# First hand-synchronised version of the gated cross-attention and sign-FFN block, pipelined over batch pairs on all five engines

A Trainium2 kernel in raw Bass, reviewed for correctness before it was run.

## The reference

~~~python
import numpy as np
import jax
import jax.numpy as jnp
def _softmax(x, axis=-1):
    return jax.nn.softmax(x, axis=axis)
def _gelu(x):
    return jax.nn.gelu(x, approximate=True)
def _silu(x):
    return jax.nn.silu(x)
def _sigmoid(x):
    return jax.nn.sigmoid(x)
def _layernorm(x, axis=-1, eps=1e-05):
    m = jnp.mean(x, axis=axis, keepdims=True)
    v = jnp.var(x, axis=axis, keepdims=True)
    return (x - m) / jnp.sqrt(v + eps)
def _scatter_add(tgt, idx, src, axis=0):
    return tgt.at[idx].add(src)
def _segment_sum(src, seg, n):
    return jax.ops.segment_sum(src, seg, n)
kernel_name = 'mk_flamingo_gated_d1_seqx_r8_8cf8cb'
def setup_inputs(seed: int=0):
    np.random.seed(seed)
    _w = jnp.asarray
    def _rec_inputs():
        import jax
        import jax.numpy as jnp
        _rk = jax.random.key(seed)
        x = -0.0003929 + 0.9999 * jax.random.normal(jax.random.fold_in(_rk, 1), (32, 64, 512), jnp.float32)
        _lenS = 64 - jax.random.randint(jax.random.fold_in(_rk, 7), (32,), 0, max(1, 64 // 4) + 1, jnp.int32)
        _lenS2 = 64 - jax.random.randint(jax.random.fold_in(_rk, 8), (32,), 0, max(1, 64 // 4) + 1, jnp.int32)
        _ctx_1024P = jax.random.normal(jax.random.fold_in(_rk, 11), (32, 16, 128), jnp.float32)
        _ctx_1024c = jax.random.dirichlet(jax.random.fold_in(_rk, 511), 0.3 * jnp.ones((16,), jnp.float32), (32, 64))
        _ctx_1024t = jnp.einsum('bsk,bkd->bsd', _ctx_1024c, _ctx_1024P)
        _ctx_1024t = _ctx_1024t * jax.lax.rsqrt(jnp.mean(jnp.square(_ctx_1024t)) + 1e-12) * 0.953939
        ctx_1024 = -1.39393e-06 + 0.999914 * (_ctx_1024t + 0.3 * jax.random.normal(jax.random.fold_in(_rk, 611), (32, 64, 128), jnp.float32))
        _g = jax.random.normal(jax.random.fold_in(_rk, 9001), (2, 1), jnp.float32)
        _g = jnp.sign(_g) * jnp.maximum(jnp.abs(_g), 1.0) + (_g == 0) * 1.0
        g_xattn = _g[0]
        g_ffn = _g[1]
        return (x, ctx_1024, g_xattn, g_ffn)
    x, ctx_1024, g_xattn, g_ffn = _rec_inputs()
    def _L0_xattn_setup():
        import jax, jax.numpy as jnp
        import numpy as np
        import math
        DIM_V = 64
        key = jax.random.key(seed)
        k1, k2, k3, k4, k5, k6 = jax.random.split(key, 6)
        B, C, N, M = (8, DIM_V, 512, 128)
        pcd_up = jax.random.normal(k1, (B, C, N), dtype=jnp.float32)
        pcd_down = jax.random.normal(k2, (B, C, M), dtype=jnp.float32)
        s = 1.0 / math.sqrt(C)
        Wq = jax.random.normal(k3, (C, C), dtype=jnp.float32) * s
        Wk = jax.random.normal(k4, (C, C), dtype=jnp.float32) * s
        Wv = jax.random.normal(k5, (C, C), dtype=jnp.float32) * s
        Wskip = jax.random.normal(k6, (C, C), dtype=jnp.float32) * s
        return {'pcd_up': pcd_up, 'pcd_down': pcd_down, 'Wq': Wq, 'Wk': Wk, 'Wv': Wv, 'Wskip': Wskip}
    _L0_xattn_all = _L0_xattn_setup()
    _L0_xattn_in = {k: v for k, v in _L0_xattn_all.items() if k in ('Wq', 'Wk', 'Wv', 'Wskip')}
    del _L0_xattn_all
    def _L0_ffn_setup():
        import jax, jax.numpy as jnp
        import numpy as np
        import math
        IN_DIM = 512
        FEATURES = 512
        BATCH, SEQ = (8, 256)
        key = jax.random.key(seed)
        kx, kk = jax.random.split(key)
        x = jax.random.normal(kx, (BATCH, SEQ, IN_DIM), dtype=jnp.float32)
        kernel = jax.random.randint(kk, (IN_DIM, FEATURES), 0, 2) > 0
        scale = jnp.asarray(1.0 / math.sqrt(IN_DIM), dtype=jnp.float32)
        return {'x': x, 'kernel': kernel, 'scale': scale}
    _L0_ffn_all = _L0_ffn_setup()
    _L0_ffn_in = {k: v for k, v in _L0_ffn_all.items() if k in ('kernel', 'scale')}
    del _L0_ffn_all
    return {'x': x, 'ctx_1024': ctx_1024, 'g_xattn': g_xattn, 'g_ffn': g_ffn, 'L0_xattn_Wq': _L0_xattn_in['Wq'], 'L0_xattn_Wk': _L0_xattn_in['Wk'], 'L0_xattn_Wv': _L0_xattn_in['Wv'], 'L0_xattn_Wskip': _L0_xattn_in['Wskip'], 'L0_ffn_kernel': _L0_ffn_in['kernel'], 'L0_ffn_scale': _L0_ffn_in['scale']}
def reference(x, ctx_1024, g_xattn, g_ffn, L0_xattn_Wq, L0_xattn_Wk, L0_xattn_Wv, L0_xattn_Wskip, L0_ffn_kernel, L0_ffn_scale):
    import jax
    import jax.numpy as jnp
    def _L0_xattn_ref(pcd_up, pcd_down, Wq, Wk, Wv, Wskip):
        import jax, jax.numpy as jnp
        import numpy as np
        import math
        DIM_V = 64
        q = jnp.einsum('oc,bcn->bon', Wq, pcd_up)
        k = jnp.einsum('oc,bcm->bom', Wk, pcd_down)
        v = jnp.einsum('oc,bcm->bom', Wv, pcd_down)
        C = q.shape[1]
        scale = jnp.sqrt(jnp.asarray(C, dtype=q.dtype))
        energy = jnp.einsum('bcn,bcm->bnm', q, k) / scale
        attention = jax.nn.softmax(energy, axis=-1)
        x = jnp.einsum('bnm,bcm->bcn', attention, v)
        skip = jnp.einsum('oc,bcn->bon', Wskip, pcd_up)
        return skip + x
    def _L0_ffn_ref(x, kernel, scale):
        import jax, jax.numpy as jnp
        import numpy as np
        import math
        IN_DIM = 512
        FEATURES = 512
        BATCH, SEQ = (8, 256)
        w = kernel.astype(x.dtype) * 2.0 - 1.0
        return scale * jnp.einsum('bsi,if->bsf', x, w)
    x = x + jnp.tanh(g_xattn[0]) * _L0_xattn_ref(_layernorm(x, axis=-1), ctx_1024, L0_xattn_Wq, L0_xattn_Wk, L0_xattn_Wv, L0_xattn_Wskip)
    x = x + jnp.tanh(g_ffn[0]) * _L0_ffn_ref(_layernorm(x, axis=-1), L0_ffn_kernel, L0_ffn_scale)
    return x
_drawn_inputs = setup_inputs
def setup_inputs(seed=0):
    import zlib
    import numpy as np
    out = dict(_drawn_inputs(seed))
    spreads = {}
    factors = {}
    for name, (base, spread) in spreads.items():
        noise = np.random.default_rng([zlib.crc32(name.encode()), seed]).standard_normal(out[name].shape)
        drawn = base * np.exp(spread * noise) if base else spread * noise
        out[name] = jnp.asarray(drawn.astype(out[name].dtype))
    for name, factor in factors.items():
        out[name] = (out[name] * factor).astype(out[name].dtype)
    return out
~~~

## The kernel

A first version; none has passed the check yet.

The kernel packs two batches of 64 channels into 128 partitions and runs 16 such pairs through layernorm, cross-attention with a skip path, a gated residual, a second layernorm and a ±1 feed-forward product. `Wk`/`Wq` are folded into one score matrix, and `tanh(g_xattn)` is folded into the value and skip weights. The normalised FFN input is split into fp16 high and low parts so that fp16 matmuls keep nearly fp32 accuracy. Each engine runs its own software pipeline, with first and last steps peeled around a `Fori`, and all ordering is done with explicit counting semaphores.

~~~python
from contextlib import ExitStack
import concourse.bass as bass
from concourse import mybir
F32 = mybir.dt.float32
F16 = mybir.dt.float16
U8 = mybir.dt.uint8
ALU = mybir.AluOpType
ACT = mybir.ActivationFunctionType
AX_X = mybir.AxisListType.X
P = 128
EPS = 1e-5
def live(count):
    return not isinstance(count, int) or count > 0
def flamingo_gated_block(nc, x, ctx, g_xattn, g_ffn, Wq, Wk, Wv, Wskip, signs, scale, out):
    B, C, N = x.shape
    M = ctx.shape[2]
    PAIRS = B * C // P
    NT = N // P
    assert 2 * C == P and M == P and N == 4 * P and PAIRS % 2 == 0 and PAIRS >= 8
    x_pairs = x.rearrange("(t b) c n -> (b c) t n", b=2)
    ctx_pairs = ctx.rearrange("(t b) c m -> (b c) t m", b=2)
    out_pairs = out.rearrange("(t b) c n -> (b c) t n", b=2)
    halves = [slice(0, C), slice(C, 2 * C)]
    with ExitStack() as stack:
        def sbuf(name, shape, dtype=F32):
            return stack.enter_context(nc.sbuf_tensor(name, shape, dtype))
        def bank(name, shape):
            return stack.enter_context(nc.psum_tensor(name, shape, F32))
        def sem(name):
            return stack.enter_context(nc.semaphore(name))
        ident = sbuf("ident", [P, P])
        minus_half = sbuf("minus_half", [P, 2])
        wq_sb = sbuf("wq_sb", [C, C])
        wk_sb = sbuf("wk_sb", [C, C])
        wskip_twice = sbuf("wskip_twice", [C, 2, C])
        wv_twice = sbuf("wv_twice", [C, 2, C])
        gates = sbuf("gates", [P, 4])
        tanh_gates = sbuf("tanh_gates", [P, 2])
        ffn_gain = sbuf("ffn_gain", [P, 1])
        signs_raw = sbuf("signs_raw", [P, NT, N], U8)
        signs_sb = sbuf("signs_sb", [P, NT, N], F16)
        score_w = sbuf("score_w", [P, P])
        skip_w = sbuf("skip_w", [P, P])
        value_w = sbuf("value_w", [P, P])
        x_all = sbuf("x_all", [P, PAIRS, N])
        ctx_in = sbuf("ctx_in", [P, 2, M])
        keys_values = sbuf("keys_values", [P, 2, 2, P])
        up = sbuf("up", [P, 2, N])
        x1 = sbuf("x1", [P, 2, N])
        minus_max = sbuf("minus_max", [P, 2, NT])
        sums = sbuf("sums", [P, 2, NT])
        inv_sums = sbuf("inv_sums", [P, 2, NT])
        probs = sbuf("probs", [P, 2, NT, M])
        probs_t = sbuf("probs_t", [P, 2, N])
        moments = sbuf("moments", [P, 2, 6])
        mean_var = sbuf("mean_var", [P, 2, 2])
        var_eps = sbuf("var_eps", [P, 2])
        minus_mean = sbuf("minus_mean", [P, 2])
        rstd = sbuf("rstd", [P, 2])
        shift = sbuf("shift", [P, 2])
        x1_normed = sbuf("x1_normed", [P, NT, P])
        turned_hi = sbuf("turned_hi", [P, NT, P], F16)
        turned_lo = sbuf("turned_lo", [P, NT, P], F16)
        ps_scores = [bank(f"ps_scores{b}", [P, NT, M]) for b in range(2)]
        ps_probs_t = [bank(f"ps_probs_t{b}", [P, N]) for b in range(2)]
        ps_attn = bank("ps_attn", [P, N])
        ps_turned = bank("ps_turned", [P, NT, P])
        ps_ffn = bank("ps_ffn", [P, N])
        ps_kv = bank("ps_kv", [P, 4, P])
        w_loaded = sem("w_loaded")
        gates_loaded = sem("gates_loaded")
        signs_loaded = sem("signs_loaded")
        x_loaded = [sem(f"x_loaded{k}") for k in range(2)]
        ctx_loaded = [sem(f"ctx_loaded{k}") for k in range(2)]
        stored = sem("stored")
        consts_set = sem("consts_set")
        ident_ready = sem("ident_ready")
        tanh_ready = sem("tanh_ready")
        gain_ready = sem("gain_ready")
        w_products = sem("w_products")
        w_ready = sem("w_ready")
        signs_ready = sem("signs_ready")
        kv_made = sem("kv_made")
        attn_made = sem("attn_made")
        ffn_made = sem("ffn_made")
        x1_turned = sem("x1_turned")
        kv_ready = sem("kv_ready")
        up_ready = sem("up_ready")
        hi_ready = sem("hi_ready")
        probs_t0_ready = sem("probs_t0_ready")
        probs_t1_ready = sem("probs_t1_ready")
        lo_ready = sem("lo_ready")
        x_measured = sem("x_measured")
        x1_ready = sem("x1_ready")
        x1_measured = sem("x1_measured")
        out_ready = sem("out_ready")
        x1_normed_ready = sem("x1_normed_ready")
        scores_made = sem("scores_made")
        max_ready = sem("max_ready")
        exp_ready = sem("exp_ready")
        inv_ready = sem("inv_ready")
        probs_ready = sem("probs_ready")
        probs_turned = sem("probs_turned")
        aggregated = sem("aggregated")
        stats_ready = sem("stats_ready")
        rstd_made = sem("rstd_made")
        norm_ready = sem("norm_ready")
        moments_seen = sem("moments_seen")
        norm_seen = sem("norm_seen")
        block = stack.enter_context(nc.Block())
        def norms_in(t):
            if isinstance(t, int):
                return slice(0 if t + 1 < PAIRS else 1, 2 if t >= 1 else 1)
            return slice(0, 2)
        @block.sync
        def _(sp):
            def load(t, par):
                if live(t - 1):
                    sp.wait_ge(x_measured, t - 1)
                sp.dma_start(x_all[:, t, :], x_pairs[:, t, :]).then_inc(x_loaded[par], 16)
                if live(t - 1):
                    sp.wait_ge(kv_made, t - 1)
                sp.dma_start(ctx_in[:, par, :], ctx_pairs[:, t, :]).then_inc(ctx_loaded[par], 16)
            def store(t):
                sp.wait_ge(out_ready, t + 1)
                sp.dma_start(out_pairs[:, t, :], x_all[:, t, :]).then_inc(stored, 16)
            load(0, 0)
            sp.dma_start(wk_sb[:, :], Wk).then_inc(w_loaded, 16)
            sp.dma_start(wq_sb[:, :], Wq).then_inc(w_loaded, 16)
            for b in range(2):
                sp.dma_start(wv_twice[:, b, :], Wv).then_inc(w_loaded, 16)
                sp.dma_start(wskip_twice[:, b, :], Wskip).then_inc(w_loaded, 16)
            load(1, 1)
            sp.dma_start(signs_raw[:, :, :], signs.rearrange("(k p) f -> p k f", p=P)).then_inc(signs_loaded, 16)
            for t in range(0, 2):
                load(t + 2, t % 2)
            with sp.Fori(2, PAIRS - 3, 2) as t:
                for par in range(2):
                    load(t + par + 2, par)
                    store(t + par - 2)
            for t in range(PAIRS - 4, PAIRS):
                store(t)
            sp.wait_ge(stored, 16 * PAIRS)
        @block.tensor
        def _(pe):
            def kv(t, par):
                pe.wait_ge(ctx_loaded[par], 16 * (t // 2 + 1) if isinstance(t, int) else (t - par) * 8 + 16)
                if live(t):
                    pe.wait_ge(kv_ready, t)
                pe.matmul(ps_kv[:, 0, :], score_w[:, :], ctx_in[:, par, :], start=True, stop=True)
                pe.matmul(ps_kv[:, 1, :], ctx_in[:, par, :], value_w[:, :], start=True, stop=True).then_inc(kv_made, 1)
            def scores(t, par):
                pe.wait_ge(up_ready, t + 1)
                pe.wait_ge(kv_ready, t + 1)
                for b, half in enumerate(halves):
                    if live(2 * t + b - 1):
                        pe.wait_ge(exp_ready, 2 * t + b - 1)
                    for j in range(NT):
                        mm = pe.matmul(ps_scores[b][:, j, :], up[half, par, j * P:(j + 1) * P],
                                       keys_values[half, par, 0, :], start=True, stop=True)
                    mm.then_inc(scores_made, 1)
            def values(t, par):
                pe.wait_ge(probs_t0_ready, t + 1)
                pe.wait_ge(probs_t1_ready, t + 1)
                for b, half in enumerate(halves):
                    mm = pe.matmul(ps_attn[half, :], keys_values[:, par, 1, half], probs_t[:, b, :],
                                   start=False, stop=True, skip_group_check=True)
                mm.then_inc(attn_made, 1)
            def ffn(t):
                pe.wait_ge(hi_ready, t + 1)
                pe.wait_ge(lo_ready, t + 1)
                if live(t):
                    pe.wait_ge(out_ready, t)
                for part in (turned_hi, turned_lo):
                    for k in range(NT):
                        mm = pe.matmul(ps_ffn[:, :], part[:, k, :], signs_sb[:, k, :],
                                       start=part is turned_hi and k == 0, stop=part is turned_lo and k == NT - 1)
                mm.then_inc(ffn_made, 1)
            def skip(t, par):
                if live(t):
                    pe.wait_ge(x1_ready, t)
                pe.matmul(ps_attn[:, :], skip_w[:, :], up[:, par, :], start=True, stop=False, skip_group_check=True)
            def turn_probs(t):
                for b in range(2):
                    pe.wait_ge(probs_ready, 2 * t + b + 1)
                    for j in range(NT):
                        mm = pe.transpose(ps_probs_t[b][:, j * P:(j + 1) * P], probs[:, b, j, :], ident[:, :])
                    mm.then_inc(probs_turned, 1)
            def turn_x1(t):
                pe.wait_ge(x1_normed_ready, t + 1)
                for k in range(NT):
                    mm = pe.transpose(ps_turned[:, k, :], x1_normed[:, k, :], ident[:, :])
                mm.then_inc(x1_turned, 1)
            def step(t, par, peeled=True):
                now = not peeled or 0 <= t < PAIRS
                before = not peeled or 1 <= t <= PAIRS
                if now:
                    scores(t, par)
                if not peeled or t + 1 < PAIRS:
                    kv(t + 1, 1 - par)
                if before:
                    values(t - 1, 1 - par)
                if not peeled or t >= 2:
                    ffn(t - 2)
                if now:
                    skip(t, par)
                    turn_probs(t)
                if before:
                    turn_x1(t - 1)
            pe.wait_ge(w_loaded, 16 * 6)
            for b, half in enumerate(halves):
                pe.matmul(ps_scores[0][half, 0, half], wk_sb[:, :], wq_sb[:, :], start=True, stop=True)
            pe.wait_ge(ident_ready, 2)
            pe.transpose(ps_scores[0][:, 1, 0:C], wskip_twice[:, :, :].rearrange("o b c -> o (b c)"), ident[0:C, 0:C])
            pe.transpose(ps_scores[0][:, 2, 0:C], wv_twice[:, :, :].rearrange("o b c -> o (b c)"),
                         ident[0:C, 0:C]).then_inc(w_products, 1)
            pe.wait_ge(w_ready, 1)
            kv(0, 0)
            for t in range(0, 2):
                step(t, t % 2)
            pe.wait_ge(signs_ready, 1)
            step(2, 0)
            with pe.Fori(3, PAIRS - 2, 2) as t:
                for odd in range(2):
                    step(t + odd, (1 + odd) % 2, peeled=False)
            for t in range(PAIRS - 1, PAIRS + 2):
                step(t, t % 2)
        @block.scalar
        def _(act):
            def head(t):
                act.wait_ge(x1_turned, t + 1)
                if live(t):
                    act.wait_ge(ffn_made, t)
                nc.scalar.activation(turned_hi[:, :, :], ps_turned[:, :, :], ACT.Copy).then_inc(hi_ready, 1)
            def exponentials(t, b):
                act.wait_ge(max_ready, 2 * t + b + 1)
                if live(2 * t + b - 1):
                    act.wait_ge(probs_turned, 2 * t + b - 1)
                for j in range(NT):
                    last = nc.scalar.activation(probs[:, b, j, :], ps_scores[b][:, j, :], ACT.Exp,
                                                bias=minus_max[:, b, j:j + 1], accum_out=sums[:, b, j:j + 1])
                last.then_inc(exp_ready, 1)
            def copy_kv(t, par):
                act.wait_ge(kv_made, t + 1)
                if live(t - 1):
                    act.wait_ge(attn_made, t - 1)
                nc.scalar.activation(keys_values[:, par, :, :], ps_kv[:, 0:2, :], ACT.Copy).then_inc(kv_ready, 1)
            def normalize(t, par):
                act.wait_ge(norm_ready, t + 1)
                nc.scalar.activation(up[:, par, :], x_all[:, t, :], ACT.Identity, bias=shift[:, 0:1],
                                     scale=rstd[:, 0:1]).then_inc(up_ready, 1)
            def step(t, par, peeled=True):
                if not peeled or t >= 2:
                    head(t - 2)
                if not peeled or 0 <= t < PAIRS:
                    exponentials(t, 0)
                    exponentials(t, 1)
                if not peeled or t + 1 < PAIRS:
                    copy_kv(t + 1, 1 - par)
                    normalize(t + 1, 1 - par)
                if not peeled or 0 <= t < PAIRS:
                    act.wait_ge(probs_turned, 2 * t + 1)
                    if live(t):
                        act.wait_ge(attn_made, t)
                    nc.scalar.activation(probs_t[:, 0, :], ps_probs_t[0][:, :], ACT.Copy).then_inc(probs_t0_ready, 1)
            act.dma_start(gates[:, 0:1], g_xattn[None, :].broadcast_to([P, 1])).then_inc(gates_loaded, 16)
            act.dma_start(gates[:, 1:2], g_ffn[None, :].broadcast_to([P, 1])).then_inc(gates_loaded, 16)
            act.dma_start(gates[:, 2:3], scale[None, :].broadcast_to([P, 1])).then_inc(gates_loaded, 16)
            act.wait_ge(gates_loaded, 48)
            nc.scalar.activation(tanh_gates[:, :], gates[:, 0:2], ACT.Tanh).then_inc(tanh_ready, 1)
            for t in range(-1, 3):
                step(t, t % 2)
            with act.Fori(3, PAIRS - 2, 2) as t:
                for odd in range(2):
                    step(t + odd, (1 + odd) % 2, peeled=False)
            for t in range(PAIRS - 1, PAIRS + 2):
                step(t, t % 2)
        @block.vector
        def _(dve):
            def rest(t):
                dve.wait_ge(hi_ready, t + 1)
                nc.vector.tensor_tensor(turned_lo[:, :, :], ps_turned[:, :, :], turned_hi[:, :, :],
                                        ALU.subtract).then_inc(lo_ready, 1)
            def maxima(t, b):
                dve.wait_ge(scores_made, 2 * t + b + 1)
                nc.vector.tensor_reduce(minus_max[:, b, :], ps_scores[b][:, :, :], AX_X, ALU.max,
                                        negate=True).then_inc(max_ready, 1)
            def measure_x(t, par):
                dve.wait_ge(x_loaded[par], 16 * (t // 2 + 1) if isinstance(t, int) else (t - par) * 8 + 16)
                nc.vector.bn_stats(moments[:, 0, :], x_all[:, t, :]).then_inc(x_measured, 1)
            def residual(t, par):
                dve.wait_ge(attn_made, t + 1)
                nc.vector.tensor_tensor(x1[:, par, :], ps_attn[:, :], x_all[:, t, :], ALU.add).then_inc(x1_ready, 1)
                dve.wait_ge(x1_ready, t + 1)
                nc.vector.bn_stats(moments[:, 1, :], x1[:, par, :]).then_inc(x1_measured, 1)
            def statistics(t):
                cols = norms_in(t)
                if cols.start == 0:
                    dve.wait_ge(x_measured, t + 2)
                if cols.stop == 2:
                    dve.wait_ge(x1_measured, t)
                dve.sem_inc(moments_seen, 1)
                if cols.start == 0:
                    last = nc.vector.bn_aggr(mean_var[:, 0, :], moments[:, 0, :])
                if cols.stop == 2:
                    last = nc.vector.bn_aggr(mean_var[:, 1, :], moments[:, 1, :])
                last.then_inc(aggregated, 1)
                dve.wait_ge(aggregated, t + 2)
                nc.vector.tensor_scalar(minus_mean[:, cols], mean_var[:, cols, 0], -1.0, None, ALU.mult)
                nc.vector.tensor_scalar(var_eps[:, cols], mean_var[:, cols, 1], EPS, None,
                                        ALU.add).then_inc(stats_ready, 1)
            def invert(t, b):
                dve.wait_ge(exp_ready, 2 * t + b + 1)
                nc.vector.reciprocal(inv_sums[:, b, :], sums[:, b, :]).then_inc(inv_ready, 1)
            def result(t, par):
                dve.wait_ge(ffn_made, t + 1)
                nc.vector.scalar_tensor_tensor(out=x_all[:, t, :], in0=ps_ffn[:, :], scalar=ffn_gain[:, 0:1],
                                               in1=x1[:, par, :], op0=ALU.mult, op1=ALU.add).then_inc(out_ready, 1)
            def step(t, par, peeled=True):
                now = not peeled or 0 <= t < PAIRS
                late = not peeled or t >= 2
                if late:
                    rest(t - 2)
                if now:
                    maxima(t, 0)
                    maxima(t, 1)
                if not peeled or t + 1 < PAIRS:
                    measure_x(t + 1, 1 - par)
                if not peeled or 1 <= t <= PAIRS:
                    residual(t - 1, 1 - par)
                if not peeled or t <= PAIRS:
                    statistics(t)
                if now:
                    invert(t, 0)
                if late:
                    result(t - 2, par)
                if now:
                    invert(t, 1)
                    dve.wait_ge(probs_turned, 2 * t + 2)
                    if live(t):
                        dve.wait_ge(attn_made, t)
                    nc.vector.tensor_copy(probs_t[:, 1, :], ps_probs_t[1][:, :]).then_inc(probs_t1_ready, 1)
            nc.vector.memset(minus_half[:, :], -0.5).then_inc(consts_set, 1)
            for w in (score_w, skip_w, value_w):
                nc.vector.memset(w[:, :], 0.0).then_inc(consts_set, 1)
            step(-1, 1)
            dve.wait_ge(tanh_ready, 1)
            nc.vector.tensor_tensor(ffn_gain[:, :], tanh_gates[:, 1:2], gates[:, 2:3], ALU.mult).then_inc(gain_ready, 1)
            dve.wait_ge(w_products, 1)
            dve.wait_ge(consts_set, 4)
            for half in halves:
                nc.vector.tensor_scalar(score_w[half, half], ps_scores[0][half, 0, half], float(C) ** -0.5, None,
                                        ALU.mult)
                nc.vector.tensor_scalar(skip_w[half, half], ps_scores[0][half, 1, 0:C], tanh_gates[half, 0:1], None,
                                        ALU.mult)
                last = nc.vector.tensor_scalar(value_w[half, half], ps_scores[0][half, 2, 0:C],
                                               tanh_gates[half, 0:1], None, ALU.mult)
            last.then_inc(w_ready, 1)
            dve.wait_ge(gain_ready, 1)
            for t in range(0, 3):
                step(t, t % 2)
            with dve.Fori(3, PAIRS - 2, 2) as t:
                for odd in range(2):
                    step(t + odd, (1 + odd) % 2, peeled=False)
            for t in range(PAIRS - 1, PAIRS + 2):
                step(t, t % 2)
        @block.gpsimd
        def _(pool):
            def norm_factors(t):
                cols = norms_in(t)
                pool.wait_ge(stats_ready, t + 2)
                nc.gpsimd.tensor_tensor(rstd[:, cols], var_eps[:, cols], minus_half[:, cols],
                                        ALU.pow).then_inc(rstd_made, 1)
                pool.wait_ge(rstd_made, t + 2)
                nc.gpsimd.tensor_tensor(shift[:, cols], minus_mean[:, cols], rstd[:, cols],
                                        ALU.mult).then_inc(norm_ready, 1)
            def normalize_x1(t, par):
                pool.wait_ge(norm_ready, t + 3)
                if live(t):
                    pool.wait_ge(x1_turned, t)
                pool.sem_inc(norm_seen, 1)
                nc.gpsimd.tensor_scalar(x1_normed[:, :, :].rearrange("p k n -> p (k n)"), x1[:, par, :],
                                        rstd[:, 1:2], shift[:, 1:2], ALU.mult, ALU.add).then_inc(x1_normed_ready, 1)
            def divide(t, b):
                pool.wait_ge(inv_ready, 2 * t + b + 1)
                nc.gpsimd.tensor_tensor(probs[:, b, :, :], probs[:, b, :, :],
                                        inv_sums[:, b, :, None].broadcast_to([P, NT, M]),
                                        ALU.mult).then_inc(probs_ready, 1)
            def step(t, par, peeled=True):
                now = not peeled or 0 <= t < PAIRS
                if now:
                    divide(t, 0)
                if not peeled or t <= PAIRS:
                    norm_factors(t)
                if not peeled or 1 <= t <= PAIRS:
                    normalize_x1(t - 1, 1 - par)
                if now:
                    divide(t, 1)
            nc.gpsimd.memset(ident[:, :], 0.0).then_inc(ident_ready, 1)
            pool.wait_ge(ident_ready, 1)
            nc.gpsimd.affine_select(out=ident[:, :], in_=ident[:, :], compare_op=ALU.not_equal, fill=1.0, base=0,
                                    pattern=[[-1, P]], channel_multiplier=1).then_inc(ident_ready, 1)
            pool.wait_ge(consts_set, 1)
            step(-1, 1)
            pool.wait_ge(signs_loaded, 16)
            for k in range(NT):
                last = nc.gpsimd.tensor_scalar(signs_sb[:, k, :], signs_raw[:, k, :], 2.0, -1.0, ALU.mult, ALU.add)
            last.then_inc(signs_ready, 1)
            for t in range(0, 3):
                step(t, t % 2)
            with pool.Fori(3, PAIRS - 2, 2) as t:
                for odd in range(2):
                    step(t + odd, (1 + odd) % 2, peeled=False)
            for t in range(PAIRS - 1, PAIRS + 2):
                step(t, t % 2)
_INS = ["x", "ctx_1024", "g_xattn", "g_ffn", "L0_xattn_Wq", "L0_xattn_Wk", "L0_xattn_Wv", "L0_xattn_Wskip",
        "L0_ffn_kernel", "L0_ffn_scale"]
def kernel(**inputs):
    import numpy as np
    import concourse.bacc as bacc
    from concourse.bass_utils import run_bass_kernel_spmd as run
    nc = bacc.Bacc("TRN2", target_bir_lowering=False, num_devices=1)
    arrays, args = {}, []
    for name in _INS:
        a = np.ascontiguousarray(inputs[name])
        arrays[f"in_{name}"] = a
        args.append(nc.dram_tensor(f"in_{name}", a.shape, mybir.dt.from_np(a.dtype), kind="ExternalInput").ap())
    shape = inputs["x"].shape
    args.append(nc.dram_tensor("out", shape, F32, kind="ExternalOutput").ap())
    flamingo_gated_block(nc, *args)
    return run(nc, [arrays], core_ids=[0]).results[0]["out"]
~~~

## The check

The check is the build for the chip, then a run in the instruction-level simulator with its race detector on. The run must end, and the outputs must be finite and agree with the reference within bounds. The ways it can end:

A. it passes
B. a data race: two accesses to the same memory (SBUF, PSUM or DRAM) that nothing orders, a PSUM bank conflict among them
C. a semaphore race: a wait that different increments can meet, or an increment or clear that is not ordered with a wait and can change what the wait sees
D. deadlock or hang: instructions wait on each other for ever, whether the build finds the cycle, the simulator stops, or the run times out
E. NaN or inf turns up in an output or on the way
F. wrong values: finite, but they differ from the reference by more than the check allows
G. a read of memory that was never written or still holds another tile's data, or an access out of bounds
H. the build refuses the kernel: no space, an operand or instruction that the hardware rules do not allow, or a check of the builder such as low-precision accumulation
I. the chip stops the program with an error

## The review, before the run

The shapes give PAIRS = 16 and NT = 4. The compute `Fori` covers steps 3..14 and the peeled steps cover -1 or 0..2 and 15..17. SP loads 4..15 and stores 0..11 in its loop, then stores 12..15. The final wait, `16 * PAIRS`, matches 16 stores.

**Normalisation scalars (highest risk).** `minus_mean`, `var_eps`, `rstd` and `shift` are single-buffered and have no direct release wait.
- DVE `statistics(t+1)` follows `maxima(t+1)`, which needs `scores(t+1)`. That needs `up_ready` t+2, hence ACT `normalize(t+1)`, hence `norm_ready` t+2. Pool has therefore read `var_eps` and `minus_mean`, and ACT has read column 0 of `rstd` and `shift`, before either pair is rewritten.
- Step 16 has no maxima. There `residual(15)` waits `attn_made` 16, which needs `probs_t1_ready` 16, which needs `divide(15,1)`. Pool issues that divide after `norm_factors(15)`. This closes.
- `norms_in` gives columns 0:1 at t = -1 and 0, 0:2 at 1..14, and 1:2 at 15 and 16. No unwritten column is read.

**Same-engine reads after writes.**
- DVE waits on `x_measured`, `x1_measured`, `aggregated`, `x1_ready`, `gain_ready` and `consts_set`.
- Pool waits on `ident_ready`, `rstd_made` and `norm_ready`.
- `moments_seen` and `norm_seen` are never waited on, so they are harmless.

**PSUM.** Eight tensors of 2 KiB fill eight banks.
- `ps_scores[b]`: PE waits `exp_ready` 2t+b-1, and exp follows max, so DVE, ACT and PE take turns.
- `ps_attn`: `skip(t)` opens with start=True and `values(t)` adds one step later. `skip(t)` first waits `x1_ready` t. Nothing else writes that bank in between.
- `ps_turned`: `rest` waits `hi_ready`, so ACT and DVE do not read together. `ffn(t-2)` waits on both parts before `turn_x1(t-1)` overwrites the bank.
- `ps_ffn` is released by `out_ready`, and `ps_kv` by `kv_ready`.
- `ps_probs_t[b]`: the next transpose needs `divide(t+1,b)`, which follows the ACT or DVE evacuation in that engine's order.
- Start flags clear bits and not data, as the Trainium skill's "PSUM — Partial Sum Buffer" states. Four start=True writes in one bank are therefore fine when none accumulates.

**SBUF reuse.**
- `up[par]`: `normalize(t+1)` follows `exponentials(t)`, hence `scores(t)`, hence `skip(t-1)`.
- `keys_values`: `copy_kv(t+1)` waits `attn_made` t.
- `probs`: exp waits `probs_turned`. `sums` and `inv_sums` are ordered through max and exp.
- `turned_hi` waits `ffn_made`, and `turned_lo` inherits that through `hi_ready`.
- `x1[par]` is rewritten in DVE step t+2, after `rest(t-1)` in step t+1 has waited `hi_ready` t, and after `result(t-1)` in step t+1: `residual(t+1)` waits `attn_made` t+2, which needs `probs_t1_ready` t+2, and DVE raises that on a copy issued after `result(t-1)`.

**Semaphores.** `load(t+2)` on the same `x_loaded`/`ctx_loaded` parity waits `x_measured` t+1 and `kv_made` t+1, so one load is in flight per semaphore. `(t - par) * 8 + 16` gives 48 for t = 4 and for t = 5, which is correct. `w_loaded` (96) and `gates_loaded` (48) are waited only at their full totals.

**Deadlock.** Within step t the order is head/rest, scores, max, kv, values, residual, statistics, exp/invert, ffn, result, the second divide, transposes. Every wait points to an earlier item or to step t-1. `store(1)` needs step 3, which needs pair 4, and pair 4 is already loaded.

**Algebra.** `wk.T @ wq` with `float(C) ** -0.5` gives the energies. The value, skip and FFN layouts match the reference. The hi/lo split loses about 2^-22, and the signs are exact in fp16.

**Operands.** No DVE instruction has two PSUM inputs. Pool touches SBUF only. Matmul operands share start partitions, and outputs start at 0 or 64. `ascontiguousarray` makes the 0-d `scale` one-dimensional.

**Least trust.** Inside the pipeline it is the scalar chain. Outside it is the build: the bool `L0_ffn_kernel` must become a `U8` DRAM tensor, because an SP DMA cannot cast. `ALU.pow` on Pool and the register-valued waits must also be accepted. No line shown refutes these.

A 0.63, B 0.08, C 0.03, D 0.04, E 0.02, F 0.04, G 0.03, H 0.12, I 0.01

Forecast: A.

## The result

The version passed the check.

## Why

The run passed, so nothing above isolates one line as decisive. What follows is read from the code. The variants described as breaking were not run.

**Norm scalars.** `minus_mean`, `var_eps`, `rstd` and `shift` exist once and are rewritten every step. Up to step 15, `statistics(t+1)` comes after `maxima(t+1)` on DVE. That needs `scores(t+1)`, which waits `pe.wait_ge(up_ready, t + 1)` with its own t one higher, so ACT's `normalize(t+1)` and Pool's `norm_factors(t)` are finished. Column 1 of `rstd` and `shift` is read by Pool in `normalize_x1(t-1)`. From step 2 on, DVE issues `rest(t-1)` before `statistics(t+1)`, and `rest` waits `hi_ready` t. That needs `x1_turned` t, hence `x1_normed_ready` t, so the old column has been read.

`norms_in` keeps the ends right. A plain `slice(0, 2)` at t = 15 would make DVE wait `x_measured` 17, while `measure_x` runs only 16 times, and the kernel would hang. The same slice at t = 0 would aggregate `moments[:, 1, :]` before its first write.

**`ps_attn`.** `skip(t)` opens the bank with `start=True, stop=False`. One step later `values(t)` adds with `start=False`. Only these two functions write the bank, and `skip` covers all 128 partitions and 512 columns. With `start=True` in `values`, the skip sum would be overwritten. Without `pe.wait_ge(x1_ready, t)`, PE could write the bank while `residual(t-1)` still reads it, because `ffn(t-2)` in between does not wait for that read.

**`ps_turned`.** ACT reads it in `head`. DVE reads it in `rest` only after `dve.wait_ge(hi_ready, t + 1)`. PE overwrites it in `turn_x1(t-1)`, after `ffn(t-2)` has waited for both `hi_ready` and `lo_ready`. Had `rest` waited only for `x1_turned`, two engines could have read one bank together and `turned_hi` could have been read early.

**`ps_probs_t`.** `values(t-1)` waits `probs_t0_ready` and `probs_t1_ready` before `turn_probs(t)` follows on PE, so both banks have been copied out.

**Order on PE and DVE.** On PE, `ffn(t-2)` stands before `turn_probs(t)`. On DVE, `result(t-2)` stands before `invert(t, 1)`. With `ffn` placed after `turn_probs`, PE would wait `probs_ready` 2t+2. That needs `divide(t,1)`, hence `invert(t,1)`, which DVE reaches only after `result(t-2)` has seen `ffn_made` t-1. PE would not yet have issued that product: a deadlock.

**DMA counts.** `load(t)` waits `x_measured` t-1 and `kv_made` t-1, and there is one semaphore per parity. The previous load on that semaphore has therefore been consumed. The loop form `(t - par) * 8 + 16` gives 48 for pairs 4 and 5, as `16 * (t // 2 + 1)` does. SP issues loads 0 to 3 and then 4 to 15 in six trips. It stores 0 to 11 in the loop and 12 to 15 after it, and 16 stores meet `16 * PAIRS`.

**Numerics.** `wk_sb.T @ wq_sb` times 64^-0.5 is the folded weight that yields the energies. The gate is folded into the value and skip weights. The ±1 signs are exact in fp16, and the low part restores most of what `turned_hi` drops.

The pass also shows that the build accepts `ALU.pow` on Pool, the register-valued waits and the boolean input. It does not show the size of the error, nor whether `moments_seen` and `norm_seen`, which nothing waits on, serve any purpose.

## On a chip

The Trainium skill's "ScalarE: Activation LUTs" gives a measured maximum of 165 ULP for exp on inputs in [1,2), while the arguments here, with the row maximum subtracted, are not in that range. How exact `ALU.pow` on Pool is on silicon rests on nothing shown.

## The review in hindsight

The forecast was right. Its highest-risk item was closed by following the unbuffered norm scalars through `maxima`, `scores` and `up_ready`, then treating step 16 on its own, where no maxima remain.

There are omissions. The review named no release for `probs_t`, `x1_normed` or `minus_max`. It closed `minus_mean`, `var_eps` and column 0 of `rstd` and `shift`, but said nothing of column 1, which `normalize_x1` reads on Pool. Pool itself rewrites that column, later in its own program order, and what orders the two is `dve.wait_ge(hi_ready, t + 1)` in `rest`, which DVE issues ahead of `statistics`.

For `ps_probs_t` it used a long chain through `divide(t+1,b)`. That chain is valid, but the waits at the top of `values` settle it directly.

The 0.12 on the build went to the boolean input, the pow operation and the register-valued waits. The printed code could not settle them, so the doubt was fair.

## What to carry to other kernels

For each buffer kept only once in a hand-synchronised pipeline, name the wait that releases it to its next writer. Repeat this for every column that has a different reader, and for the peeled first and last steps where the usual chain is missing. When two engines serve each other twice in one step, write both program orders side by side before moving a call. Give DMA semaphores one load in flight each, as the Trainium skill's "DMA: Bandwidth & Descriptors" asks, or wait only for the full total.
